# A change to a kernel

A Trainium2 kernel in raw Bass for eight cores. Each change is traced through the code before it is run; then its result is given, and at the end why.

## The inputs

From the reference program:

~~~python
kernel_name = 'mk_seq_postln_d1_jaxref_2048_784d1f'
def setup_inputs(seed: int = 0):
    np.random.seed(seed)
    _w = jnp.asarray
    def _L0_attn_setup():
        import jax, jax.numpy as jnp
        import numpy as np
        NUM_HEADS = 16
        HEAD_DIM = 128
        key = jax.random.key(seed)
        x = jax.random.normal(key, (2, 2048, 2048), dtype=jnp.float32)
        return {'x': x}
    _L0_attn_in = _L0_attn_setup()
    def _L0_ffn_setup():
        import jax, jax.numpy as jnp
        import numpy as np
        from jax import lax
        H = 2048
        I = 1408
        E = 16
        TOP_K = 6
        IS = 2 * I
        def _swiglu(x, w13_, w2_):
            gu = x @ w13_.T
            g, u = jnp.split(gu, 2, axis=-1)
            return jax.nn.silu(g) * u @ w2_.T
        key = jax.random.key(seed)
        ks = jax.random.split(key, 6)
        return {'hidden_states': jax.random.normal(ks[0], (1, 2048, H), jnp.float32), 'gate_w': jax.random.normal(ks[1], (E, H), jnp.float32) * 0.02, 'w13': jax.random.normal(ks[2], (E, 2 * I, H), jnp.float32) * 0.02, 'w2': jax.random.normal(ks[3], (E, H, I), jnp.float32) * 0.02, 'sw13': jax.random.normal(ks[4], (2 * IS, H), jnp.float32) * 0.02, 'sw2': jax.random.normal(ks[5], (H, IS), jnp.float32) * 0.02}
    _L0_ffn_in = _L0_ffn_setup()
    _d = {
        "L0_attn_x": _L0_attn_in["x"],
        "L0_ffn_gate_w": _L0_ffn_in["gate_w"],
        "L0_ffn_w13": _L0_ffn_in["w13"],
        "L0_ffn_w2": _L0_ffn_in["w2"],
        "L0_ffn_sw13": _L0_ffn_in["sw13"],
        "L0_ffn_sw2": _L0_ffn_in["sw2"],
    }
    _x0 = _d["L0_attn_x"]
    _d["L0_attn_x"] = jax.random.normal(jax.random.fold_in(jax.random.key(seed), 1), (4, 2048, 2048), dtype=_x0.dtype)
    del _x0
    return _d
~~~

## The kernel

This version passes the check below. Parts that the changes do not touch are left out, as marked.

~~~python
import numpy as np
import ml_dtypes
import concourse.bass as bass
import concourse.mybir as mybir
from concourse import bacc
from concourse.bass_utils import run_bass_kernel_spmd
F32 = mybir.dt.float32
BF16 = mybir.dt.bfloat16
I32 = mybir.dt.int32
I16 = mybir.dt.int16
U32 = mybir.dt.uint32
U8 = mybir.dt.uint8
AF = mybir.ActivationFunctionType
ALU = mybir.AluOpType
AX = mybir.AxisListType
B = 4
L = 2048
H = 2048
NH = 16
NT = 8
NE = 16
IC = 11
SCALE = 1.0 / float(np.sqrt(128.0))
CBIG = 1.0e30
CAP = 1024
TORD = [0, 4, 1, 5, 2, 6, 3, 7]
N_LIST = [16, 14, 12, 10, 8, 6, 4, 2]
SEQ = [0, 7, 1, 6, 2, 5, 3, 4]
STEPS = 8 * NH
LAG = 6
VW = 130
JORD = [x for i in range(11) for x in (i, 11 + i)]
SJORD = [x for i in range(22) for x in (i, 22 + i)]
def build_program(nc):
    d_xmy = nc.dram_tensor("xmy", [1024, H], F32, kind="ExternalInput").ap()
    d_xv = nc.dram_tensor("xv", [NH, 128, L], F32, kind="ExternalInput").ap()
    d_xk = nc.dram_tensor("xk", [NH, 128, L], F32, kind="ExternalInput").ap()
    d_w13 = nc.dram_tensor("w13t", [NE, 11, 128, 4096], F32, kind="ExternalInput").ap()
    d_sw13 = nc.dram_tensor("sw13t", [22, 128, 4096], F32, kind="ExternalInput").ap()
    d_w2 = nc.dram_tensor("w2t", [NE, 4, 128, IC * 512], F32, kind="ExternalInput").ap()
    d_sw2 = nc.dram_tensor("sw2t", [8, 128, IC * 512], F32, kind="ExternalInput").ap()
    d_gw = nc.dram_tensor("gwt", [16, 128, 16], F32, kind="ExternalInput").ap()
    d_id = nc.dram_tensor("identb", [128, 128], BF16, kind="ExternalInput").ap()
    d_mask = nc.dram_tensor("maskb", [128, 256], BF16, kind="ExternalInput").ap()
    d_one = nc.dram_tensor("onesb", [128, 128], BF16, kind="ExternalInput").ap()
    d_lts = nc.dram_tensor("ltsm", [128, 128], BF16, kind="ExternalInput").ap()
    d_gcon = nc.dram_tensor("gcon", [128, 48], F32, kind="ExternalInput").ap()
    d_tokid = nc.dram_tensor("tokid", [128, 8], I32, kind="ExternalInput").ap()
    d_out = nc.dram_tensor("out", [1024, H], F32, kind="ExternalOutput").ap()
    d_x1 = nc.dram_tensor("x1rows", [1024, H], BF16, kind="Internal").ap()
    d_list = nc.dram_tensor("toklist", [128 * 128, 1], I32, kind="Internal").ap()
    d_ybase = nc.dram_tensor("ybase", [128, NE * 32], F32, kind="ExternalInput").ap()
    d_y = nc.dram_tensor("yrows", [2 * CAP, H], BF16, kind="Internal").ap()
    d_yaddr = nc.dram_tensor("yaddr", [1, NE * 32], I32, kind="Internal").ap()
    y_bytes = d_y.bitcast(U8).rearrange("r c -> (r c)")
    from contextlib import ExitStack
    with ExitStack() as ctx:
        def sb(name, cols, dt):
            return ctx.enter_context(nc.sbuf_tensor(name, [128, cols], dt))
        def sem(name):
            return ctx.enter_context(nc.semaphore(name))
        stream = sb("stream", NT * H, F32)
        xt = sb("xt", NT * H, BF16)
        arena = sb("arena", 25600, BF16)
        wbufs = [sb(f"wb{i}", 4096, BF16) for i in range(4)]
        wsbufs = [sb(f"ws{i}", IC * 512, BF16) for i in range(2)]
        idb = sb("idb", 128, BF16)
        oneb = sb("oneb", 128, BF16)
        ltsb = sb("ltsb", 128, BF16)
        maskb = sb("maskb_sb", 256, BF16)
        sgs = [sb("sg0", 512, F32), sb("sg1", 512, F32)]
        comb = sb("comb", NT * 16, F32)
        cidx = sb("cidx", NT * 16, I32)
        tlist = sb("tlist", 128, I32)
        ridx = sb("ridx", NT * 6, I32)
        nreg = sb("nreg", NE * 10, I16)
        gcon = sb("gconb", 48, F32)
        tokid = sb("tokidb", 8, I32)
        stv = sb("stat", 96, F32)
        ps_big = ctx.enter_context(nc.psum_tensor("pb_big", [128, 2048], F32))
        ps_small = ctx.enter_context(nc.psum_tensor("pb_small", [128, 1024], F32))
        pbth = [ctx.enter_context(nc.psum_tensor(f"pbt{i}", [128, 1024], BF16)) for i in "AB"]
        pbs = [ps_big[:, 512 * i:512 * i + 512] for i in range(4)]
        pbs += [ps_small[:, 512 * i:512 * i + 512] for i in range(2)]
        pb4, pb5 = pbs[4], pbs[5]
        s_xin = [sem(f"s_xin{i}") for i in range(NT)]
        s_const = sem("s_const")
        s_constc = sem("s_constc")
# ... lines 89 to 101 left out
        s_pvev = sem("s_pvev")
        s_xt = sem("s_xt")
        s_sq = sem("s_sq")
        s_var = sem("s_var")
        s_std = sem("s_std")
        s_ln = sem("s_ln")
# ... lines 108 to 119 left out
        s_xr = [sem(f"s_xr{i}") for i in range(4)]
        s_tr = [sem("s_tr0"), sem("s_tr1")]
        s_trev = [sem("s_trev0"), sem("s_trev1")]
        s_m1g = sem("s_m1g")
        s_m1u = sem("s_m1u")
        s_silu = sem("s_silu")
        s_mul = sem("s_mul")
        s_m2 = sem("s_m2")
        s_m2ev = [sem("s_m2ev0"), sem("s_m2ev1")]
        s_y = [sem(f"s_y{i}") for i in range(8)]
        s_cb = [sem(f"s_cb{i}") for i in range(3)]
        s_cbz = sem("s_cbz")
        s_addr = sem("s_addr")
        s_yz = sem("s_yz")
        s_zero = sem("s_zero")
        s_addrd = sem("s_addrd")
        s_comb = sem("s_comb")
        def ar(off, n):
            return arena[:, off:off + n]
        VB = [xt[:, 2080 * i:2080 * i + 16 * VW] for i in range(3)]
        KTB = [ar(15360 + 2048 * i, 2048) for i in range(2)]
        KIN = [wbufs[i][:].bitcast(F32) for i in range(2)]
        VIN = [wbufs[2 + i][:].bitcast(F32) for i in range(2)]
        IDT, ONE = idb[:], oneb[:]
        def units(i):
            ncols = N_LIST[SEQ[i % 8]] * 128
            return [(0, 1024), (1024, ncols)] if i % 2 == 0 else [(0, ncols)]
        def unit_no(i, u):
            return 3 * (i // 2) + (u if i % 2 == 0 else 2)
        def s_psum(i):
            return ps_big if i % 2 == 0 else ps_small
        def p_buf(i):
            r = i // 2 % 3
            return xt[:, 6240 + 2048 * r:8288 + 2048 * r] if i % 2 == 0 else xt[:, 12384 + 1024 * r:13408 + 1024 * r]
        def pt_buf(i):
            r = i // 2 % 5
            return ar(2048 * r, 2048) if i % 2 == 0 else ar(10240 + 1024 * r, 1024)
        def pt_use(i):
            return 16 * (i // 10 + 1)
        def o_psum(i):
            return pbth[i % 2][:].bitcast(F32)
        def junk(n):
            return ar(16384, H) if n == 0 else ar(0, H)
        XR0, CB0, H0 = 0, 8192, 14336
        GWS = ar(H0 + 11008, 256)
        def scratch(off, cols):
            return ar(H0 + 4096 + 2 * off, 2 * cols).bitcast(F32)
        def st_tile(tt):
            return stream[:, tt * H:(tt + 1) * H]
        def x1r(tt):
            return ar(tt * H, H) if tt < 7 else wsbufs[1][:, 0:H]
        def xrow(t):
            return ar(XR0 + (t % 4) * H, H)
        def yslot(i):
            return ar(CB0 + i * 512, 512)
        def cbuf(t):
            return ar(CB0 + (t % 3) * H, H)
        def hcol(k, half):
            return ar(H0 + k * 1024 + half * 512, 512)
        def m1_no(e, k):
            return 22 + e * 11 + k
        def m2_bank(n):
            return pbs[n % 6][:, 0:512]
        def turn_after(g, i):
            return 3 * g + i if i < 3 and 3 * g + i < 8 else None
        def m2_no(e, g, i):
            return 64 + e * 32 + g * 8 + i
        def xr_use(e, t):
            return 2 * e + t // 4 + 1
        def cb_use(e, t):
            return (8 * e + t) // 3 + 1
        def cslot(e, t):
            return (8 * e + t) % 3
        with nc.Block() as block:
            @block.sync
            def _(E):
                def load_k(h):
                    if h >= 2:
                        E.wait_ge(s_kcast, h - 1)
                    E.dma_start(out=KIN[h % 2], in_=d_xk[h]).then_inc(s_kin[h % 2], 16)
                def load_v(h):
                    if h >= 2:
                        E.wait_ge(s_vcast, h - 1)
                    E.dma_start(out=VIN[h % 2], in_=d_xv[h]).then_inc(s_vin[h % 2], 16)
# ... lines 204 to 207 left out
                for i in range(STEPS):
# ... lines 209 to 218 left out
                    if h == 0:
                        tt = SEQ[idx]
                        E.dma_start(out=st_tile(tt), in_=d_xmy[tt * 128:(tt + 1) * 128, :]).then_inc(s_xin[tt], 16)
                E.wait_ge(s_fill, 1)
                E.dma_start(out=d_list.rearrange("(p c) o -> p (c o)", p=128), in_=tlist[:]
# ... lines 224 to 231 left out
                E.wait_ge(s_addr, 1)
                E.dma_start(out=d_yaddr, in_=scratch(1280, 512)[0:1, :].bitcast(I32)).then_inc(s_addrd, 16)
                E.wait_ge(s_zero, 1)
                for a in range(2 * CAP // 128):
                    E.dma_start(out=d_y[a * 128:(a + 1) * 128, :], in_=xrow(3)).then_inc(s_yz, 16)
                E.wait_ge(s_ids, 16 * 48)
                E.dma_start(out=tlist[:], in_=d_list.rearrange("(p c) o -> p (c o)", p=128)
                            ).then_inc(s_list, 16)
                E.wait_ge(s_addrd, 16)
                for e in range(NE):
                    if e > 1:
                        E.wait_ge(s_comb, 8 * (e - 1))
                    for g in range(4):
                        n0 = e * 32 + g * 8
                        regs = [E.alloc_register(f"yaddr{n0 + i}") for i in range(8)]
                        E.load(regs, d_yaddr[0:1, n0:n0 + 8])
                        at = [E.snap(r, donate=True) for r in regs]
                        for i in range(8):
                            n = m2_no(e, g, i)
                            rows = y_bytes[bass.ds(at[i], 128 * 2 * H)].rearrange("(p c) -> p c", p=128)
                            E.wait_ge(s_m2ev[n % 2], n // 2 + 1)
                            E.dma_start(out=rows[:, 0:1024], in_=yslot(i).bitcast(U8),
                                        bounds_check="skip_entire_dma").then_inc(s_y[i], 16)
                        for r in regs:
                            E.free_register(r)
                for idx, tt in enumerate(SEQ):
                    E.wait_ge(s_ln, NT + idx + 1)
                    E.dma_start(out=d_out[tt * 128:(tt + 1) * 128, :], in_=st_tile(tt)
                                ).then_inc(s_out, 16)
                E.wait_ge(s_out, 16 * NT)
            @block.gpsimd
            def _(E):
                def cast_k(h):
                    E.wait_ge(s_kin[h % 2], 16 * (h // 2 + 1))
                    if h >= 2:
                        E.wait_ge(s_qk, 12 * (h - 1))
                    E.tensor_copy(KTB[h % 2], KIN[h % 2]).then_inc(s_kcast, 1)
                def cast_v(h):
                    E.wait_ge(s_vin[h % 2], 16 * (h // 2 + 1))
                    if h >= 3:
                        E.wait_ge(s_pv, 8 * (h - 2))
                    E.tensor_copy(VB[h % 3].rearrange("p (kt d) -> p kt d", d=VW)[:, :, 0:128],
                                  VIN[h % 2].rearrange("p (kt d) -> p kt d", d=128)).then_inc(s_vcast, 1)
                def load_w13(j):
                    if j >= 22 + NE * 11:
                        return
                    if j >= 4:
                        E.wait_ge(s_m1u, j - 3)
                    src = d_sw13[j] if j < 22 else d_w13[(j - 22) // 11, (j - 22) % 11]
                    E.dma_start(out=wbufs[j % 4][:], in_=src).then_inc(s_w13[j % 4], 16)
                def load_w2(wj):
                    if wj >= 8 + NE * 4:
                        return
                    if wj >= 2:
                        E.wait_ge(s_m2, 8 * (wj - 1))
                    src = d_sw2[wj] if wj < 8 else d_w2[(wj - 8) // 4, (wj - 8) % 4]
                    E.dma_start(out=wsbufs[wj % 2][:], in_=src).then_inc(s_w2[wj % 2], 16)
                def fetch_rows(e, t):
                    if e >= NE:
                        return
                    if t >= 4:
                        E.wait_ge(s_tr[1], 8 * e + t - 3)
                    elif e > 0:
                        E.wait_ge(s_tr[1], 8 * e + t - 3)
                    E.indirect_dma_start(
                        out=xrow(t), out_offset=None, in_=d_x1,
                        in_offset=bass.IndirectOffsetOnAxis(
                            ap=tlist[:, e * 8 + t:e * 8 + t + 1].bitcast(U32), axis=0),
                        bounds_check=last_row, oob_is_err=False).then_inc(s_xr[t % 4], 16)
                def fetch_y(e, t):
                    if e < 0:
                        return
                    if t == 0:
                        for i in range(8):
                            E.wait_ge(s_y[i], 16 * 4 * (e + 1))
                    if 8 * e + t >= 3:
                        E.wait_ge(s_comb, 8 * e + t - 2)
                    E.indirect_dma_start(
                        out=ar(CB0 + cslot(e, t) * H, H), out_offset=None, in_=d_y,
                        in_offset=bass.IndirectOffsetOnAxis(
                            ap=cidx[:, t * 16 + e:t * 16 + e + 1].bitcast(U32), axis=0),
                        bounds_check=last_y, oob_is_err=False).then_inc(s_cb[cslot(e, t)], 16)
                last_row, last_y, last_id = (E.alloc_register(n) for n in ("last_row", "last_y", "last_id"))
                E.reg_mov(last_row, 1023)
                E.reg_mov(last_y, 2 * CAP - 1)
                E.reg_mov(last_id, 128 * 128 - 1)
                for h in range(NH):
                    cast_k(h)
                    cast_v(h)
                    if h == 1:
                        E.dma_start(out=GWS.rearrange("p (a b) -> p a b", b=16),
                                    in_=d_gw.rearrange("a p b -> p a b")).then_inc(s_gw, 16)
                E.wait_ge(s_kcast, NH)
                E.wait_ge(s_vcast, NH)
                E.wait_ge(s_pv, STEPS)
                for j in range(2):
                    load_w13(j)
                E.wait_ge(s_xt, 16 * NT)
                for j in range(2, 4):
                    load_w13(j)
                load_w2(0)
                for j in range(11):
                    load_w13(j + 4)
                    if j == 5:
                        E.wait_ge(s_x1, 16 * NT)
                        load_w2(1)
                    if j == 2:
                        E.wait_ge(s_idx, 1)
                        E.wait_ge(s_filled, 16)
                    if j >= 3:
                        for n in range(6 * (j - 3), 6 * (j - 2)):
                            tt, r = divmod(n, 6)
                            E.indirect_dma_start(
                                out=d_list, out_offset=bass.IndirectOffsetOnAxis(
                                    ap=ridx[:, n:n + 1].bitcast(U32), axis=0),
                                in_=tokid[:, tt:tt + 1], in_offset=None,
                                bounds_check=last_id, oob_is_err=False).then_inc(s_ids, 16)
                for wj in range(4):
                    load_w2(wj + 2)
                for j in range(11, 22):
                    load_w13(j + 4)
                    if j == 13:
                        E.wait_ge(s_list, 16)
                        E.wait_ge(s_x1, 16 * NT)
                        E.wait_ge(s_yz, 16 * (2 * CAP // 128))
                        for t in range(4):
                            fetch_rows(0, t)
# ... lines 359 to 363 left out
                E.wait_ge(s_cbz, 1)
                for e in range(NE):
                    for k in range(11):
                        load_w13(m1_no(e, k) + 4)
                        if k == 1:
                            for t in range(3):
                                fetch_y(e - 1, t)
                        elif 4 <= k <= 8:
                            fetch_y(e - 1, k - 1)
                        if k in (2, 3, 9, 10):
                            fetch_rows(e + 1, {2: 0, 3: 1, 9: 2, 10: 3}[k])
                    for g in range(4):
                        if g < 2:
                            for t in ((4, 5, 6), (7,))[g]:
                                fetch_rows(e + 1, t)
                        load_w2(8 + e * 4 + g + 2)
                for t in range(8):
                    fetch_y(NE - 1, t)
            @block.tensor
            def _(E):
                def scores(i):
                    h, idx = divmod(i, 8)
                    ncols = N_LIST[SEQ[idx]] * 128
                    for u, (lo, hi) in enumerate(units(i)):
                        n = unit_no(i, u)
                        if n >= 3:
                            E.wait_ge(s_exp, n - 2)
                        last = hi == ncols
                        for c in range(lo, hi, 512):
                            w = min(512, hi - c)
                            ins = E.matmul(s_psum(i)[:, c:c + w], KTB[h % 2][:, ncols - 128:ncols],
                                           KTB[h % 2][:, c:c + w], start=True, stop=not (last and c + w == hi))
                        if last:
                            ins = E.matmul(s_psum(i)[:, ncols - 256:ncols], IDT, maskb[:], start=False, stop=True)
                        ins.then_inc(s_qk, 1)
                def values(i):
                    h, idx = divmod(i, 8)
                    N = N_LIST[SEQ[idx]]
                    E.wait_ge(s_pt[i % 10], pt_use(i))
                    if i >= 2:
                        E.wait_ge(s_pvev, i - 1)
                    for kt in range(N):
                        ins = E.matmul(o_psum(i)[:, 0:129], pt_buf(i)[:, kt * 128:(kt + 1) * 128],
                                       VB[h % 3][:, kt * VW:kt * VW + 129],
                                       start=(kt == 0), stop=(kt == N - 1))
                    ins.then_inc(s_pv, 1)
# ... lines 410 to 423 left out
                E.wait_ge(s_gw, 16)
                E.wait_ge(s_xt, 16 * NT)
                for hc in range(16):
                    for tt in range(NT):
# ... lines 428 to 433 left out
                def positions():
                    mask = ar(H0 + 10752, 128)
                    E.wait_ge(s_msk, 1)
                    E.matmul(pb5[:, 0:128], ltsb[:], mask, start=True, stop=False, skip_group_check=True)
                    for t in range(NT):
                        for t2 in range(t + 1, NT):
                            E.matmul(pb5[:, t2 * 16:(t2 + 1) * 16], ONE, mask[:, t * 16:(t + 1) * 16],
                                     start=False, stop=False, skip_group_check=True)
                    for t in range(NT):
                        ins = E.matmul(pb5[:, 128:144], ONE, mask[:, t * 16:(t + 1) * 16],
                                       start=False, stop=(t == NT - 1), skip_group_check=True)
                    ins.then_inc(s_pos, 1)
# ... lines 446 to 474 left out
                def turn_rows(e, t):
                    if e >= NE:
                        return
                    E.wait_ge(s_xr[t % 4], 16 * xr_use(e, t))
                    for b in range(2):
                        if 8 * e + t > 0:
                            E.wait_ge(s_trev[b], 8 * e + t)
                        for q in range(8):
                            hc = 8 * b + q
                            ins = E.transpose(pbth[b][:, q * 128:(q + 1) * 128],
                                              xrow(t)[:, hc * 128:(hc + 1) * 128], IDT)
                        ins.then_inc(s_tr[b], 1)
                def shared_m2(ihalf):
                    E.wait_ge(s_mul, 11 * (ihalf + 1))
                    if ihalf == 0:
                        E.wait_ge(s_idx, 1)
                    for wj in range(4 * ihalf, 4 * ihalf + 4):
                        E.wait_ge(s_w2[wj % 2], 16 * (wj // 2 + 1))
                        for tt in range(NT):
                            m2(wj * 8 + tt, wj, tt, None)
                            if wj >= 4 and turn_after(wj - 4, tt) is not None:
                                turn_rows(0, turn_after(wj - 4, tt))
                    for b in range(2):
                        E.wait_ge(s_m2ev[b], 16 * (ihalf + 1))
# ... lines 499 to 531 left out
            def _(E):
# ... lines 533 to 536 left out
                def peak(i):
                    for u, (lo, hi) in enumerate(units(i)):
                        E.wait_ge(s_qk, unit_no(i, u) + 1)
                        c = i % 8 + 16 * u
                        E.reduce_max(stv[:, c:c + 1], s_psum(i)[:, lo:hi], axis=AX.X, negate=True)
                def shift(i):
                    dst, first = stv[:, 8 + i % 8:9 + i % 8], stv[:, i % 8:i % 8 + 1]
                    if i % 2 == 0:
                        ins = E.tensor_scalar(dst, first, stv[:, 16 + i % 8:17 + i % 8], SCALE,
                                              op0=ALU.min, op1=ALU.mult)
                    else:
                        ins = E.tensor_scalar(dst, first, SCALE, None, op0=ALU.mult)
                    ins.then_inc(s_max, 1)
                def total(j):
                    E.wait_ge(s_pv, j + 1)
                    E.reciprocal(stv[:, 24 + j % 8:25 + j % 8], o_psum(j)[:, 128:129])
                def add_out(j):
                    h, idx = divmod(j, 8)
                    s = SEQ[idx]
                    if h == 0:
                        E.wait_ge(s_xin[s], 16)
                    dst = stream[:, s * H + h * 128: s * H + (h + 1) * 128]
                    E.scalar_tensor_tensor(out=dst, in0=o_psum(j)[:, 0:128], scalar=stv[:, 24 + j % 8:25 + j % 8],
                                           in1=dst, op0=ALU.mult, op1=ALU.add).then_inc(s_pvev, 1)
                def ln_sum(idx):
                    E.reduce_sum(stv[:, 32 + idx:33 + idx], st_tile(SEQ[idx]), axis=AX.X)
                def ln_stats(n, g):
                    c = 4 * g
                    E.wait_ge(s_sq, NT * n + 4 * (g + 1))
                    E.drain()
                    mean, var, t = stv[:, 48 + c:52 + c], stv[:, 56 + c:60 + c], stv[:, 64 + c:68 + c]
                    rstd, nb = stv[:, 72 + c:76 + c], stv[:, 80 + c:84 + c]
                    E.tensor_scalar(mean, stv[:, 32 + c:36 + c], 1.0 / H, None, op0=ALU.mult)
                    E.tensor_scalar(var, stv[:, 40 + c:44 + c], 1.0 / H, None, op0=ALU.mult)
                    E.drain()
                    E.tensor_mul(t, mean, mean)
                    E.drain()
                    E.tensor_sub(var, var, t)
                    E.drain()
                    E.tensor_scalar(var, var, 1e-5, None, op0=ALU.add)
                    E.drain().then_inc(s_var, 1)
                    E.wait_ge(s_std, 2 * n + g + 1)
                    E.reciprocal(rstd, stv[:, 88 + c:92 + c])
                    E.drain()
                    E.tensor_mul(t, rstd, rstd)
                    E.drain()
                    E.tensor_mul(t, t, var)
                    E.drain()
                    E.tensor_scalar(t, t, -0.5, 1.5, op0=ALU.mult, op1=ALU.add)
                    E.drain()
                    E.tensor_mul(rstd, rstd, t)
                    E.drain()
                    E.scalar_tensor_tensor(out=nb, in0=mean, scalar=-1.0, in1=rstd, op0=ALU.mult, op1=ALU.mult)
                    E.drain()
                for i in range(STEPS + LAG + 1):
                    j = i - LAG - 1
                    if i < STEPS:
                        peak(i)
                    if j >= 0:
                        total(j)
                    E.drain()
                    if i < STEPS:
                        shift(i)
                    if j >= 0:
                        add_out(j)
                    if STEPS - 8 <= j < STEPS - 4:
                        E.drain()
                        ln_sum(j - STEPS + 8)
                for g in range(2):
                    if g == 1:
# ... lines 607 to 609 left out
                    for idx in range(4 * g, 4 * g + 4):
                        tt = SEQ[idx]
                        E.tensor_scalar(x1r(tt), st_tile(tt), stv[:, 48 + idx:49 + idx], stv[:, 72 + idx:73 + idx],
                                        op0=ALU.subtract, op1=ALU.mult).then_inc(s_cast, 1)
                def te(ap):
                    return ap.rearrange("p (t e) -> p t e", e=16)
                def over_e(ap):
                    return ap.unsqueeze(2).to_broadcast([128, 8, 16])
                def over_t(ap):
                    return ap.unsqueeze(1).to_broadcast([128, 8, 16])
                lg, ex, mk, cc = (scratch(128 * i, 128) for i in range(4))
# ... lines 621 to 625 left out
                def choose():
                    E.wait_ge(s_gmm, 1)
                    E.reduce_max(ml, te(pb4[:, 0:128]), axis=AX.X)
                    E.drain()
                    E.tensor_tensor(te(lg), te(pb4[:, 0:128]), over_e(ml), op=ALU.subtract)
                    E.drain().then_inc(s_gmx, 1)
                    E.wait_ge(s_gexp, 1)
                    for tt in range(NT):
                        E.max(out=m8[:, tt * 8:(tt + 1) * 8], in_=ex[:, tt * 16:(tt + 1) * 16])
                    E.drain()
                    for tt in range(NT):
                        E.max_index(out=i8[:, tt * 8:(tt + 1) * 8], in_max=m8[:, tt * 8:(tt + 1) * 8],
                                    in_values=ex[:, tt * 16:(tt + 1) * 16])
                    E.drain()
                    E.tensor_copy(i8f, i8)
                    E.drain()
                    E.tensor_tensor(
                        hot.rearrange("p (t r e) -> p t r e", t=8, r=6),
                        i8f.rearrange("p (t r) -> p t r", r=8)[:, :, 0:6].unsqueeze(3).to_broadcast([128, 8, 6, 16]),
                        gcon[:, 0:16].unsqueeze(1).unsqueeze(1).to_broadcast([128, 8, 6, 16]), op=ALU.is_equal)
                    E.drain()
                    E.reduce_sum(te(mk), hot.rearrange("p (t r e) -> p t e r", t=8, r=6), axis=AX.X)
                    E.drain()
                    E.tensor_copy(maskb, mk).then_inc(s_msk, 1)
                    E.tensor_mul(cc, ex, mk)
                    E.reduce_sum(den, te(ex), axis=AX.X)
                    E.drain()
                    E.reduce_sum(tsum, te(cc), axis=AX.X)
                    E.drain()
                    E.scalar_tensor_tensor(out=den, in0=den, scalar=1e-20, in1=tsum, op0=ALU.mult, op1=ALU.add)
                    E.drain()
                    E.reciprocal(den, den)
                    E.drain()
                    E.tensor_tensor(te(comb[:]), te(cc), over_e(den), op=ALU.mult)
# ... lines 660 to 662 left out
                def place():
# ... lines 664 to 672 left out
                    E.drain()
                    E.tensor_tensor(nb, pb5[:, 128:144], na, op=ALU.subtract)
                    E.tensor_scalar(nd, na, -1.0, 512.0, op0=ALU.mult, op1=ALU.add)
                    E.tensor_tensor(te(ge), te(pos), over_t(na), op=ALU.is_ge)
                    E.drain()
                    E.tensor_tensor(te(ge), te(ge), over_t(nd), op=ALU.mult)
                    E.drain()
                    E.tensor_add(cp, pos, ge)
                    E.drain()
                    E.tensor_copy(cpi, cp)
                    E.tensor_tensor(te(cp), te(cp), over_t(gcon[:, 16:32]), op=ALU.add)
                    E.tensor_scalar(ge, mk, -32768.0, 32768.0, op0=ALU.mult, op1=ALU.add)
                    E.drain()
                    E.tensor_add(cidx[:], cp, ge)
                    E.tensor_scalar(pos.bitcast(I32), cpi, 127, 7, op0=ALU.bitwise_and,
                                    op1=ALU.logical_shift_left)
                    E.drain()
                    E.tensor_scalar(cpi, cpi, 7, None, op0=ALU.logical_shift_right)
                    E.drain()
                    E.tensor_tensor(cp, pos.bitcast(I32), cpi, op=ALU.add)
                    E.drain()
                    E.tensor_tensor(te(cp), te(cp), over_t(gcon[:, 32:48]), op=ALU.add)
                    E.drain()
                    E.tensor_tensor(
                        prod.rearrange("p (t r e) -> p t r e", t=8, r=6),
                        hot.rearrange("p (t r e) -> p t r e", t=8, r=6),
                        te(cp).unsqueeze(2).to_broadcast([128, 8, 6, 16]), op=ALU.mult)
                    E.drain()
                    E.reduce_sum(pos[:, 0:48], prod.rearrange("p (a e) -> p a e", e=16), axis=AX.X)
                    E.drain()
                    E.tensor_copy(ridx[:], pos[:, 0:48])
# ... lines 704 to 719 left out
                def mul(j):
                    k = j if j < 11 else (j - 11) % 11
                    E.wait_ge(s_m1u, j + 1)
                    E.wait_ge(s_silu, j + 1)
                    for half in range(2):
                        ins = E.tensor_mul(hcol(k, half), sgs[half][:], pbs[2 + half][:, 0:512])
                    ins.then_inc(s_mul, 1)
                def shared_ev(wj):
                    q, hb = divmod(wj, 2)
                    for tt in range(NT):
                        n = wj * 8 + tt
                        c0 = tt * H + (q % 2) * 1024 + hb * 512
                        dst = stream[:, c0:c0 + 512]
                        E.wait_ge(s_m2, n + 1)
                        E.scalar_tensor_tensor(out=dst, in0=m2_bank(n), scalar=1.0, in1=dst,
                                               op0=ALU.mult, op1=ALU.add).then_inc(s_m2ev[n % 2], 1)
                        if wj >= 4 and turn_after(wj - 4, tt) is not None:
                            turned(0, turn_after(wj - 4, tt))
                def turned(e, t):
                    if e >= NE:
                        return
                    E.wait_ge(s_tr[0], 8 * e + t + 1)
                    E.tensor_copy(xt[:].rearrange("p (hc c) -> p hc c", hc=16)[:, 0:8, t * 128:(t + 1) * 128],
                                  pbth[0][:].rearrange("p (a b) -> p a b", a=8)).then_inc(s_trev[0], 1)
                def combine(e, t):
                    if e < 0:
                        return
                    E.wait_ge(s_cb[cslot(e, t)], 16 * cb_use(e, t))
                    E.scalar_tensor_tensor(out=st_tile(t), in0=ar(CB0 + cslot(e, t) * H, H),
                                           scalar=comb[:, t * 16 + e:t * 16 + e + 1], in1=st_tile(t),
                                           op0=ALU.mult, op1=ALU.add).then_inc(s_comb, 1)
                E.wait_ge(s_ln, NT)
                choose()
                mul(0)
                place()
                for j in range(1, 11):
                    if j == 6:
                        E.wait_ge(s_addrd, 16)
                        E.wait_ge(s_x1, 16 * NT)
                        E.memset(xrow(3), 0.0).then_inc(s_zero, 1)
                    mul(j)
                for wj in range(4):
                    shared_ev(wj)
                E.wait_ge(s_x1, 16 * NT)
                E.memset(ar(CB0, 3 * H), 0.0).then_inc(s_cbz, 1)
                for j in range(11, 22):
                    mul(j)
                for wj in range(4, 8):
                    shared_ev(wj)
                E.drain()
                for e in range(NE):
                    for k in range(11):
                        mul(m1_no(e, k))
                        if 3 <= k:
                            combine(e - 1, k - 3)
                    if e > 0:
                        E.wait_ge(s_comb, 8 * e)
                    for g in range(4):
                        for i in range(8):
                            n = m2_no(e, g, i)
                            if n % 2 == 0:
                                E.wait_ge(s_m2, n + 1)
                                if e * 4 + g > 0:
                                    E.wait_ge(s_y[i], 16 * (e * 4 + g))
                                E.tensor_copy(yslot(i), m2_bank(n)).then_inc(s_m2ev[0], 1)
                            if turn_after(g, i) is not None:
                                turned(e + 1, turn_after(g, i))
                for t in range(8):
                    combine(NE - 1, t)
                E.drain()
                for idx in range(8):
                    ln_sum(idx)
                for g in range(2):
                    ln_stats(1, g)
                    for idx in range(4 * g, 4 * g + 4):
                        tt = SEQ[idx]
                        E.tensor_scalar(st_tile(tt), st_tile(tt), stv[:, 48 + idx:49 + idx], stv[:, 72 + idx:73 + idx],
                                        op0=ALU.subtract, op1=ALU.mult).then_inc(s_ln, 1)
            @block.scalar
            def _(E):
                for dst, src in ((IDT, d_id), (maskb[:], d_mask)):
                    E.dma_start(out=dst, in_=src).then_inc(s_const, 16)
                for dst, src in ((ONE, d_one), (ltsb[:], d_lts), (gcon[:], d_gcon), (tokid[:], d_tokid),
                                 (scratch(2440, 512), d_ybase)):
                    E.dma_start(out=dst, in_=src).then_inc(s_constc, 16)
                for i in range(STEPS):
                    E.wait_ge(s_max, i + 1)
                    if i >= 6:
                        E.wait_ge(s_pt[(i - 6) % 10], pt_use(i - 6))
                    for lo, hi in units(i):
                        E.activation(p_buf(i)[:, lo:hi], s_psum(i)[:, lo:hi], AF.Exp,
                                     bias=stv[:, 8 + i % 8:9 + i % 8], scale=SCALE).then_inc(s_exp, 1)
                def ln_squares(n, g):
                    for idx in range(4 * g, 4 * g + 4):
                        tt = SEQ[idx]
                        if n == 0:
                            E.wait_ge(s_pvev, 8 * (NH - 1) + idx + 1)
                        else:
                            E.wait_ge(s_comb, 8 * (NE - 1) + tt + 1)
                        if idx > 0:
                            E.wait_ge(s_sq, NT * n + idx)
                        E.activation(junk(n), st_tile(tt), AF.Square, accum_out=stv[:, 40 + idx:41 + idx]
                                     ).then_inc(s_sq, 1)
                def ln_std(n, g):
                    E.wait_ge(s_var, 2 * n + g + 1)
                    E.activation(stv[:, 88 + 4 * g:92 + 4 * g], stv[:, 56 + 4 * g:60 + 4 * g], AF.Sqrt
                                 ).then_inc(s_std, 1)
                ln_squares(0, 0)
                ln_std(0, 0)
                ln_squares(0, 1)
                ln_std(0, 1)
                for idx, tt in enumerate(SEQ):
                    E.wait_ge(s_cast, idx + 1)
                    E.activation(st_tile(tt), st_tile(tt), AF.Identity, bias=stv[:, 80 + idx:81 + idx],
                                 scale=stv[:, 72 + idx:73 + idx]).then_inc(s_ln, 1)
                E.wait_ge(s_gmx, 1)
                E.activation(scratch(128, 128), scratch(0, 128), AF.Exp).then_inc(s_gexp, 1)
                def silu(j):
                    E.wait_ge(s_m1g, j + 1)
                    if j > 0:
                        E.wait_ge(s_mul, j)
                    for half in range(2):
                        ins = E.activation(sgs[half][:], pbs[half][:, 0:512], AF.Silu)
                    ins.then_inc(s_silu, 1)
                def turned(e, t):
                    if e >= NE:
                        return
                    E.wait_ge(s_tr[1], 8 * e + t + 1)
                    E.activation(xt[:].rearrange("p (hc c) -> p hc c", hc=16)[:, 8:16, t * 128:(t + 1) * 128],
                                 pbth[1][:].rearrange("p (a b) -> p a b", a=8), AF.Copy).then_inc(s_trev[1], 1)
                for j in range(22):
                    silu(j)
                for t in range(8):
                    turned(0, t)
                for e in range(NE):
                    for k in range(11):
                        silu(m1_no(e, k))
                    E.wait_ge(s_cbz, 1)
                    if e > 0:
                        E.wait_ge(s_comb, 8 * e)
                    for g in range(4):
                        for i in range(8):
                            n = m2_no(e, g, i)
                            if n % 2 == 1:
                                E.wait_ge(s_m2, n + 1)
                                if e * 4 + g > 0:
                                    E.wait_ge(s_y[i], 16 * (e * 4 + g))
                                E.activation(yslot(i), m2_bank(n), AF.Copy).then_inc(s_m2ev[1], 1)
                            if turn_after(g, i) is not None:
                                turned(e + 1, turn_after(g, i))
                ln_squares(1, 0)
                ln_std(1, 0)
                ln_squares(1, 1)
                ln_std(1, 1)
    return nc
def _host_prep(L0_ffn_gate_w, L0_ffn_w13, L0_ffn_w2, L0_ffn_sw13, L0_ffn_sw2):
    gw = np.asarray(L0_ffn_gate_w, dtype=np.float32)
    w13 = np.asarray(L0_ffn_w13, dtype=np.float32)
    w2 = np.asarray(L0_ffn_w2, dtype=np.float32)
    sw13 = np.asarray(L0_ffn_sw13, dtype=np.float32)
    sw2 = np.asarray(L0_ffn_sw2, dtype=np.float32)
    w13t = w13.reshape(16, 22, 128, 16, 128).transpose(0, 1, 4, 3, 2).reshape(16, 22, 128, 2048)
    w13t = np.ascontiguousarray(
        w13t[:, JORD].reshape(16, 11, 2, 128, 2048).transpose(0, 1, 3, 2, 4).reshape(16, 11, 128, 4096))
    sw13t = sw13.reshape(44, 128, 16, 128).transpose(0, 3, 2, 1).reshape(44, 128, 2048)
    sw13t = np.ascontiguousarray(
        sw13t[SJORD].reshape(22, 2, 128, 2048).transpose(0, 2, 1, 3).reshape(22, 128, 4096))
    w2t = np.ascontiguousarray(
        w2.transpose(0, 2, 1).reshape(16, 11, 128, 4, 512).transpose(0, 3, 2, 1, 4).reshape(16, 4, 128, 5632))
    sw2t = np.ascontiguousarray(
        sw2.T.reshape(2, 11, 128, 4, 512).transpose(0, 3, 2, 1, 4).reshape(8, 128, 5632))
    gwt = np.ascontiguousarray(gw.T.reshape(16, 128, 16))
    identb = np.eye(128, dtype=ml_dtypes.bfloat16)
    dd = np.arange(128)[:, None]
    kl = np.arange(128)[None, :]
    onesb = np.ones((128, 128), dtype=ml_dtypes.bfloat16)
    masks = np.zeros((2, 128, 256), dtype=np.float32)
    masks[1, :, 0:128] = -CBIG
    masks[:, :, 128:256] = -CBIG * (kl > dd)
    masks = masks.astype(ml_dtypes.bfloat16)
    lts = (dd < kl).astype(ml_dtypes.bfloat16)
    ee = np.arange(16, dtype=np.float32)
    gcon = np.broadcast_to(np.concatenate([ee, ee % 2 * CAP, ee * 8])[None, :], (128, 48)).copy()
    tokid = np.ascontiguousarray(np.arange(1024, dtype=np.int32).reshape(8, 128).T)
    e, g, i = np.meshgrid(np.arange(16), np.arange(4), np.arange(8), indexing="ij")
    yb = (e % 2 * CAP + np.array(TORD)[i] * 128) * (2 * H) + g * 1024
    ybase = np.broadcast_to(yb.reshape(1, -1).astype(np.float32), (128, 512)).copy()
    return (w13t, sw13t, w2t, sw2t, gwt, identb, onesb, masks,
            lts, gcon, tokid, ybase)
def _row_tiles(role):
    return [(N_LIST[s] - 1 - role) for s in range(8)]
# ... lines 911 to 949 left out
~~~

## The check

Each version is built for the chip and then run in the instruction-level simulator with its race detector on. The run must end, and the outputs must be finite and agree with the reference within bounds. A version can fail by a data race, a semaphore race, a deadlock, NaN or inf, wrong values, a read of memory that it has not written, or a refusal by the build. The simulator fills memory that was never written with NaN and refuses most reads of bytes that still belong to an earlier tile.

## Change 1, to the kernel above

~~~diff
--- before.py
+++ after.py
@@ -69,6 +69,7 @@
         ltsb = sb("ltsb", 128, BF16)
         maskb = sb("maskb_sb", 256, BF16)
         sgs = [sb("sg0", 512, F32), sb("sg1", 512, F32)]
+        cidx2 = sb("cidx2", 16, I32)
         comb = sb("comb", NT * 16, F32)
         cidx = sb("cidx", NT * 16, I32)
         tlist = sb("tlist", 128, I32)
@@ -129,6 +130,10 @@
         s_y = [sem(f"s_y{i}") for i in range(8)]
         s_cb = [sem(f"s_cb{i}") for i in range(3)]
         s_cbz = sem("s_cbz")
+        s_tail = [sem(f"s_tail{i}") for i in range(8)]
+        s_half = [sem(f"s_half{i}") for i in range(2)]
+        s_nb = sem("s_nb")
+        s_lnb = sem("s_lnb")
         s_addr = sem("s_addr")
         s_yz = sem("s_yz")
         s_zero = sem("s_zero")
@@ -159,7 +164,7 @@
         def o_psum(i):
             return pbth[i % 2][:].bitcast(F32)
         def junk(n):
-            return ar(16384, H) if n == 0 else ar(0, H)
+            return ar(16384, H) if n == 0 else sgs[0][:].bitcast(BF16)
         XR0, CB0, H0 = 0, 8192, 14336
         GWS = ar(H0 + 11008, 256)
         def scratch(off, cols):
@@ -188,6 +193,8 @@
             return 2 * e + t // 4 + 1
         def cb_use(e, t):
             return (8 * e + t) // 3 + 1
+        def tail_slot(half, t):
+            return ar(XR0 + t * 1024, 1024) if half == 0 else ar(H0 + t * 1024, 1024)
         def cslot(e, t):
             return (8 * e + t) % 3
         with nc.Block() as block:
@@ -255,7 +262,10 @@
                         for r in regs:
                             E.free_register(r)
                 for idx, tt in enumerate(SEQ):
-                    E.wait_ge(s_ln, NT + idx + 1)
+                    if idx < 6:
+                        E.wait_ge(s_ln, NT + idx + 1)
+                    else:
+                        E.wait_ge(s_lnb, idx - 5)
                     E.dma_start(out=d_out[tt * 128:(tt + 1) * 128, :], in_=st_tile(tt)
                                 ).then_inc(s_out, 16)
                 E.wait_ge(s_out, 16 * NT)
@@ -377,8 +387,18 @@
                             for t in ((4, 5, 6), (7,))[g]:
                                 fetch_rows(e + 1, t)
                         load_w2(8 + e * 4 + g + 2)
-                for t in range(8):
-                    fetch_y(NE - 1, t)
+                last_y2 = E.alloc_register("last_y2")
+                E.reg_mov(last_y2, 4 * CAP - 1)
+                E.wait_ge(s_tr[1], 8 * NE)
+                for half in range(2):
+                    for i in range(8):
+                        E.wait_ge(s_y[i], 16 * (4 * (NE - 1) + 2 + 2 * half))
+                    for t in SEQ:
+                        E.indirect_dma_start(
+                            out=tail_slot(half, t), out_offset=None, in_=d_y.rearrange("r (h c) -> (r h) c", h=2),
+                            in_offset=bass.IndirectOffsetOnAxis(
+                                ap=cidx2[:, half * 8 + t:half * 8 + t + 1].bitcast(U32), axis=0),
+                            bounds_check=last_y2, oob_is_err=False).then_inc(s_tail[t], 16)
             @block.tensor
             def _(E):
                 def scores(i):
@@ -562,8 +582,12 @@
                     E.reduce_sum(stv[:, 32 + idx:33 + idx], st_tile(SEQ[idx]), axis=AX.X)
                 def ln_stats(n, g):
                     c = 4 * g
-                    E.wait_ge(s_sq, NT * n + 4 * (g + 1))
-                    E.drain()
+                    E.wait_ge(s_sq, NT * (n + n) + 4 * (g + 1))
+                    E.drain()
+                    if n == 1:
+                        for a, b in ((32 + c, c), (40 + c, 8 + c)):
+                            E.tensor_add(stv[:, a:a + 4], stv[:, a:a + 4], stv[:, b:b + 4])
+                        E.drain()
                     mean, var, t = stv[:, 48 + c:52 + c], stv[:, 56 + c:60 + c], stv[:, 64 + c:68 + c]
                     rstd, nb = stv[:, 72 + c:76 + c], stv[:, 80 + c:84 + c]
                     E.tensor_scalar(mean, stv[:, 32 + c:36 + c], 1.0 / H, None, op0=ALU.mult)
@@ -587,7 +611,7 @@
                     E.tensor_mul(rstd, rstd, t)
                     E.drain()
                     E.scalar_tensor_tensor(out=nb, in0=mean, scalar=-1.0, in1=rstd, op0=ALU.mult, op1=ALU.mult)
-                    E.drain()
+                    E.drain().then_inc(s_nb, 1)
                 for i in range(STEPS + LAG + 1):
                     j = i - LAG - 1
                     if i < STEPS:
@@ -684,6 +708,10 @@
                     E.tensor_scalar(ge, mk, -32768.0, 32768.0, op0=ALU.mult, op1=ALU.add)
                     E.drain()
                     E.tensor_add(cidx[:], cp, ge)
+                    E.drain()
+                    for half in range(2):
+                        E.tensor_scalar(cidx2[:, half * 8:half * 8 + 8], te(cidx[:])[:, :, NE - 1], 2, half,
+                                        op0=ALU.mult, op1=ALU.add)
                     E.tensor_scalar(pos.bitcast(I32), cpi, 127, 7, op0=ALU.bitwise_and,
                                     op1=ALU.logical_shift_left)
                     E.drain()
@@ -748,6 +776,14 @@
                     E.scalar_tensor_tensor(out=st_tile(t), in0=ar(CB0 + cslot(e, t) * H, H),
                                            scalar=comb[:, t * 16 + e:t * 16 + e + 1], in1=st_tile(t),
                                            op0=ALU.mult, op1=ALU.add).then_inc(s_comb, 1)
+                def add_half(half, idx):
+                    t = SEQ[idx]
+                    dst = st_tile(t)[:, half * 1024:half * 1024 + 1024]
+                    E.wait_ge(s_tail[t], 16 * (half + 1))
+                    E.scalar_tensor_tensor(out=dst, in0=tail_slot(half, t),
+                                           scalar=comb[:, t * 16 + NE - 1:t * 16 + NE], in1=dst, op0=ALU.mult,
+                                           op1=ALU.add, accum_out=stv[:, 32 * half + idx:32 * half + idx + 1]
+                                           ).then_inc(s_half[half], 1)
                 E.wait_ge(s_ln, NT)
                 choose()
                 mul(0)
@@ -784,17 +820,22 @@
                                 E.tensor_copy(yslot(i), m2_bank(n)).then_inc(s_m2ev[0], 1)
                             if turn_after(g, i) is not None:
                                 turned(e + 1, turn_after(g, i))
-                for t in range(8):
-                    combine(NE - 1, t)
-                E.drain()
-                for idx in range(8):
-                    ln_sum(idx)
-                for g in range(2):
-                    ln_stats(1, g)
-                    for idx in range(4 * g, 4 * g + 4):
-                        tt = SEQ[idx]
-                        E.tensor_scalar(st_tile(tt), st_tile(tt), stv[:, 48 + idx:49 + idx], stv[:, 72 + idx:73 + idx],
-                                        op0=ALU.subtract, op1=ALU.mult).then_inc(s_ln, 1)
+                            if e == NE - 1 and g == 3:
+                                add_half(0, i)
+                def normal(idx):
+                    tt = SEQ[idx]
+                    E.tensor_scalar(st_tile(tt), st_tile(tt), stv[:, 48 + idx:49 + idx], stv[:, 72 + idx:73 + idx],
+                                    op0=ALU.subtract, op1=ALU.mult).then_inc(s_ln, 1)
+                for idx in range(5):
+                    add_half(1, idx)
+                ln_stats(1, 0)
+                for idx in range(5, 8):
+                    add_half(1, idx)
+                for idx in range(4):
+                    normal(idx)
+                ln_stats(1, 1)
+                for idx in range(4, 6):
+                    normal(idx)
             @block.scalar
             def _(E):
                 for dst, src in ((IDT, d_id), (maskb[:], d_mask)):
@@ -809,24 +850,27 @@
                     for lo, hi in units(i):
                         E.activation(p_buf(i)[:, lo:hi], s_psum(i)[:, lo:hi], AF.Exp,
                                      bias=stv[:, 8 + i % 8:9 + i % 8], scale=SCALE).then_inc(s_exp, 1)
-                def ln_squares(n, g):
+                def ln_squares(g):
                     for idx in range(4 * g, 4 * g + 4):
                         tt = SEQ[idx]
-                        if n == 0:
-                            E.wait_ge(s_pvev, 8 * (NH - 1) + idx + 1)
-                        else:
-                            E.wait_ge(s_comb, 8 * (NE - 1) + tt + 1)
+                        E.wait_ge(s_pvev, 8 * (NH - 1) + idx + 1)
                         if idx > 0:
-                            E.wait_ge(s_sq, NT * n + idx)
-                        E.activation(junk(n), st_tile(tt), AF.Square, accum_out=stv[:, 40 + idx:41 + idx]
+                            E.wait_ge(s_sq, idx)
+                        E.activation(junk(0), st_tile(tt), AF.Square, accum_out=stv[:, 40 + idx:41 + idx]
                                      ).then_inc(s_sq, 1)
+                def half_squares(half, idx):
+                    E.wait_ge(s_half[half], idx + 1)
+                    E.wait_ge(s_sq, NT * (1 + half) + idx)
+                    c = 8 + 32 * half + idx
+                    E.activation(junk(1), st_tile(SEQ[idx])[:, half * 1024:half * 1024 + 1024], AF.Square,
+                                 accum_out=stv[:, c:c + 1]).then_inc(s_sq, 1)
                 def ln_std(n, g):
                     E.wait_ge(s_var, 2 * n + g + 1)
                     E.activation(stv[:, 88 + 4 * g:92 + 4 * g], stv[:, 56 + 4 * g:60 + 4 * g], AF.Sqrt
                                  ).then_inc(s_std, 1)
-                ln_squares(0, 0)
+                ln_squares(0)
                 ln_std(0, 0)
-                ln_squares(0, 1)
+                ln_squares(1)
                 ln_std(0, 1)
                 for idx, tt in enumerate(SEQ):
                     E.wait_ge(s_cast, idx + 1)
@@ -867,10 +911,17 @@
                                 E.activation(yslot(i), m2_bank(n), AF.Copy).then_inc(s_m2ev[1], 1)
                             if turn_after(g, i) is not None:
                                 turned(e + 1, turn_after(g, i))
-                ln_squares(1, 0)
-                ln_std(1, 0)
-                ln_squares(1, 1)
-                ln_std(1, 1)
+                for idx in range(8):
+                    half_squares(0, idx)
+                for g in range(2):
+                    for idx in range(4 * g, 4 * g + 4):
+                        half_squares(1, idx)
+                    ln_std(1, g)
+                E.wait_ge(s_nb, 4)
+                for idx in range(6, 8):
+                    tt = SEQ[idx]
+                    E.activation(st_tile(tt), st_tile(tt), AF.Identity, bias=stv[:, 80 + idx:81 + idx],
+                                 scale=stv[:, 72 + idx:73 + idx]).then_inc(s_lnb, 1)
     return nc
 def _host_prep(L0_ffn_gate_w, L0_ffn_w13, L0_ffn_w2, L0_ffn_sw13, L0_ffn_sw2):
     gw = np.asarray(L0_ffn_gate_w, dtype=np.float32)
~~~

### Trace

1. Hunks in order.
- New `cidx2` (16 I32) and semaphores `s_tail[8]`, `s_half[2]`, `s_nb`, `s_lnb`.
- `junk(1)` moves to `sgs[0]`. `tail_slot` is arena 0..8191 (half 0) or 14336..22527 (half 1).
- Sync: the last two stores wait on `s_lnb`.
- Gpsimd: `fetch_y(NE-1, t)` becomes 16 half-row gathers.
- Vector: `ln_stats` count, half sums and `s_nb`; `cidx2` computed in `place`; `add_half`; a new tail order.
- Scalar: `half_squares`, and Identity on two tiles.

2. Space, in bytes per partition. `stream` 65536, `xt` 32768, `arena` 51200, `wb` 32768 and `ws` 22528 give 204800. Three 128-column constants 768, mask 512 and `sgs` 4096 give 210176. `comb`, `cidx`, `tlist` 1536; `ridx` 192; `nreg` 320; `gcon` 192; `tokid` 32; `stat` 384: 212832. With `cidx2` at 64 the total is 212896, against 208 KiB = 212992. It fits by 96 bytes.

3. Index. `cidx2` = 2*`cidx`+half, from `te(cidx[:])[:, :, 15]`, shape [128,8], after a drain. The largest masked values are near 70000, exact in fp32. A masked row gives at least 65536, above 4*1024-1 = 4095, so it is skipped. `d_y` seen as "(r h) c" has 4096 rows of 1024. The base `g * 1024` bytes puts g=0,1 in columns 0..1023 and g=2,3 in 1024..2047, which agrees with the halves.

4. Is the half-0 data complete? `s_y[i]` takes one 16 per (e,g). After e=15, g=1 that is 62 uses; the code waits 16*(60+2) = 992. The g=2 evacuation of slot i waits `16 * (e * 4 + g)` = 992 before its own write, so no later store can fill that count. Half 1 waits 1024. Both are exact.

5. Do half-0 gathers collide in DRAM with stores of g=2,3? The columns are disjoint. The printed code already has 48 unordered scatters into `d_list`, whose access cannot be counted as the whole table without colliding. No byte overlap exists here.

6. Slots. Half 0 covers the four `xrow` slots. The gather waits `s_tr[1]` >= 128, the last transpose of (15,7), and transposes complete in order. Half 1 covers `hcol` 0..7; all 64 uses of every `s_y[i]` imply that every second matmul of e=15 has been evacuated. `yslot` (8192..12287) lies outside both. Rows skipped by bounds keep earlier finite x rows, zeros or h values, and `comb` is 0 there.

7. `stat` columns. `add_half` sums go to 0..7 and 32..39, squares to 8..15 and 40..47. `ln_stats(1, g)` adds c to 32+c and 8+c to 40+c. The old uses of 0..15 ended with attention. The `scalar_tensor_tensor` reads and writes SBUF, with a [128,1] accumulator; a drain stands before its reader.

8. Counts of `s_sq`: 8 from the first norm, then half 0 gives 9..16 and half 1 gives 17..24. `ln_stats(1,0)` waits 16+4 = 20, `(1,1)` waits 24. `half_squares(1,0)` waits 16. The chain meets. For n=0 the value remains 4 and 8.

9. `junk(1)`: `sgs[0]` is 512 F32, so 1024 BF16, the required width. Its last reader, `mul` of expert 15, reached `s_mul`, then matmuls, then `s_m2`, on which Scalar waits. Closed.

10. Final norm. `s_ln` is 8, then six vector steps make 14; sync waits 9..14. `s_nb` gets 2 from the first norm and reaches 4. Scalar normalises tiles 3 and 4 (idx 6,7) and raises `s_lnb` to 1, 2; sync waits idx-5 = 1, 2. Vector's `normal(0..3)` follow squares counted to 20, and 4,5 follow 24. No stream access is left open.

11. Deadlock? The last weight load, wj=71, waits `s_m2` >= 560, the end of g=1. Then come the half-0 gathers. Vector waits for them only in g=3, and g=1 evacuations do not depend on them. Removing `combine(15)` leaves `s_comb` at 120; the largest printed wait is 8*15 = 120. No cycle.

12. `s_tail[t]`: each receives 16 from half 0 and 16 from half 1. Vector waits `E.wait_ge(s_tail[t], 16 * (half + 1))`, so the first wait is 16. Is the half-1 gather of t issued only after that first wait? Gpsimd has no wait on `s_tail` or `s_half`; between the halves only `s_y[i]` >= 1024 stands.

13. Vector in e=15, g=3 runs: evacuate i=0, `add_half(0,0)`, `add_half(0,1)`, evacuate i=2, and so on to evacuate i=6, `add_half(0,6)`, `add_half(0,7)`. `s_y[6]` = 1024 needs n=574, hence `s_m2ev[0]` >= 288, hence the evacuation at i=6. That follows the waits of idx 0..5, so tiles 0,7,1,6,2,5 are ordered.

14. For idx 6 and 7 (tiles 3 and 4) the wait comes after the last even evacuation. `s_y[7]` depends on n=575, evacuated by Scalar, whose waits are `s_m2` and `s_y[7]` >= 1008, neither depending on those adds. Thus gpsimd may issue the half-1 gathers of tiles 3 and 4 while Vector still stands before `s_tail[3]` >= 16.

15. Can gather order close it? The Trainium skill's DMA page says completion through one engine or queue is not ordered, and that two DMAs in flight sharing one semaphore can meet a wait early. Half-1 engine increments can then combine with part of half 0 to make 16. `add_half(0,6)` would read an incompletely landed slot. Elsewhere the reused DMA semaphores `s_xr`, `s_cb`, `s_w13` and `s_y` have their next DMA behind the consumer's progress.

16. Weighing: addresses, counts, space and norm order close. The unordered second increments of `s_tail[3]` and `s_tail[4]` remain. In usual timing half 0 lands long before, so values would probably be right, but the ordering is absent on every schedule. The forecast is a semaphore race report. The doubt is whether the detector orders gathers of one queue.

Verdict before the run: it fails with a semaphore race (chance of passing: 24 in 100).

### Result

The version was refused by the build.

~~~text
AssertionError: ran out of SBUF while allocating tensor stat (dt.float32[128, 96]); need 384B, have 320B (base=229024, top=229344)
  line 968, in kernel: build_program(nc)
  line 80, in build_program: stv = sb("stat", 96, F32)
  line 59, in sb: return ctx.enter_context(nc.sbuf_tensor(name, [128, cols], dt))
~~~

## Trying a fix

The build stops at stat: 96 F32 columns need 384B, base=229024 and top=229344 leave 320B. The lines before stat take 212512 bytes, so allocation starts at 16512. Only 212832 bytes are usable, exactly the kernel's total before the change. `cidx2 = sb("cidx2", 16, I32)` adds the missing 64. A repair can give the indices 64 bytes already allocated. The attention mask serves: its last matmul raises `s_qk`, for which `peak(127)` waits before Vector reaches `place`. stat columns 16 to 31 would also do by the printed lines. Steps 12 to 15 find a second fault: half-1 increments of `s_tail[3]` and `s_tail[4]` follow neither the first wait nor its counted increments. A Pool wait on `s_half[0]` supplies that order.

~~~diff
--- before.py
+++ after.py
@@ -70,5 +70,5 @@
         maskb = sb("maskb_sb", 256, BF16)
         sgs = [sb("sg0", 512, F32), sb("sg1", 512, F32)]
-        cidx2 = sb("cidx2", 16, I32)
+        cidx2 = maskb[:, 0:32].bitcast(I32)
         comb = sb("comb", NT * 16, F32)
         cidx = sb("cidx", NT * 16, I32)
@@ -394,4 +394,6 @@
                     for i in range(8):
                         E.wait_ge(s_y[i], 16 * (4 * (NE - 1) + 2 + 2 * half))
+                    if half == 1:
+                        E.wait_ge(s_half[0], 8)
                     for t in SEQ:
                         E.indirect_dma_start(
~~~

The total returns to 212832 bytes, which the kernel already fitted. The 32 BF16 mask columns hold 16 I32 indices and have no printed use after attention. `s_half[0]` reaches 8 from half-0 gathers and evacuations alone, so the new Pool wait closes no cycle. Left-out lines might still read the mask, and the detector might treat half-row gathers and the g=2,3 stores as overlapping. Those doubts are moderate beside two closed faults. Chance of passing: 77 in 100.

The patched version passed the check.

The run confirms that the views fit and that the patched version passes the simulator; it was not run on a chip. The patch cures the space shortage. Neither hunk was tested alone, so the race is argued, not shown. Waiting for 8 also holds half-1 gathers of tiles that need no such wait; a wait for 7 before the gather of tile 3 and for 8 before that of tile 4 would give the missing order. The forecast's doubt about the mask concerns left-out lines, and so does its "no printed use after attention": the printed `E.tensor_copy(maskb, mk)` in `choose` writes a `maskb` that left-out lines appear to bind to the arena view that `positions` reads.

## Why change 1 failed

The rule that decides is that the allocations must end at or below the top, and it comes from the message; the Trainium skill's SBUF page gives only "≈208 KiB" usable. Before the change the sizes filled that room exactly, with nothing to spare. No printed line explains the 128 bytes below the first tensor, beyond the 16 KiB of descriptor scratch, or the 32 bytes short of 224 KiB at the top.

On a chip. The build refuses this version, so no program exists and nothing reaches a chip.

The trace in hindsight. Step 2 went wrong. Its sum, 212896, is correct, but "It fits by 96 bytes" took 208 KiB as an exact limit, though the page writes "≈208 KiB usable". A 96-byte margin against an approximate figure could not be closed as a fit; 160 bytes reserved beyond the 16 KiB turn it into a shortage of 64. All the tensor sizes were printed, and a new tensor in so full an allocation was the first thing the build would meet. The reserved bytes themselves stand only in the message.

Steps 12 to 15 named a second fault: half-1 gathers of tiles 3 and 4 can raise `s_tail` before the wait for 16 is met. That reasoning holds in the printed code. The patched version orders them, but the failing version never reached the semaphore check, so no result confirms a report. Step 16 repeated the error of step 2 by counting space among the points that close, and ranked the race first, although a refusal by the build would precede any run.

To carry over. When a change adds an SBUF tensor to a raw kernel whose printed sizes come within a few hundred bytes of 208 KiB, treat that limit as approximate: a margin of 96 bytes does not show a fit. Look for a buffer that is dead from the first write of the data to its last read and could have held it.
